# Edge accumulation in PSUM: per-tile start flags instead of ScalarE clears, a coverage check on the slot windows, and retuned product placement

A Trainium2 kernel in raw Bass, reviewed for correctness before it was run.

## The reference

~~~python
import numpy as np
import jax
import jax.numpy as jnp
def _softmax(x, axis=-1):
    return jax.nn.softmax(x, axis=axis)
def _gelu(x):
    return jax.nn.gelu(x, approximate=True)
def _silu(x):
    return jax.nn.silu(x)
def _sigmoid(x):
    return jax.nn.sigmoid(x)
def _layernorm(x, axis=-1, eps=1e-05):
    m = jnp.mean(x, axis=axis, keepdims=True)
    v = jnp.var(x, axis=axis, keepdims=True)
    return (x - m) / jnp.sqrt(v + eps)
def _scatter_add(tgt, idx, src, axis=0):
    return tgt.at[idx].add(src)
def _segment_sum(src, seg, n):
    return jax.ops.segment_sum(src, seg, n)
kernel_name = 'mk_gnn_preln_d2_gnn_r8_6b447d'
def setup_inputs(seed: int=0):
    np.random.seed(seed)
    _w = jnp.asarray
    def _rec_inputs():
        import jax
        import jax.numpy as jnp
        _gk = jax.random.key(seed)
        x = -6.415e-05 + 1 * jax.random.normal(jax.random.fold_in(_gk, 1), (1250, 512), jnp.float32)
        src = jax.random.randint(jax.random.fold_in(_gk, 2), (40000,), 0, 1250, jnp.int32)
        dst = jnp.minimum((1250 * jax.random.uniform(jax.random.fold_in(_gk, 3), (40000,)) ** 2.0).astype(jnp.int32), 9999)
        _o = jnp.argsort(dst, stable=True)
        src = src[_o]
        dst = dst[_o]
        edge_type_32 = jax.random.randint(jax.random.fold_in(_gk, 13), (40000,), 0, 32, jnp.int32)
        edge_weight1 = jax.random.uniform(jax.random.fold_in(_gk, 14), (40000, 1), jnp.float32, 0.0, 0.999996)
        return (x, src, dst, edge_type_32, edge_weight1)
    x, src, dst, edge_type_32, edge_weight1 = _rec_inputs()
    def _L0_gnn_setup():
        import jax, jax.numpy as jnp
        import numpy as np
        N_NODES = 2500
        N_EDGES = 40000
        IN_FEAT = 512
        OUT_FEAT = 512
        NUM_RELS = 32
        NUM_BASES = 8
        key = jax.random.key(seed)
        ks = jax.random.split(key, 8)
        x = jax.random.normal(ks[0], (N_NODES, IN_FEAT), dtype=jnp.float32)
        bases = jax.random.normal(ks[1], (NUM_BASES, IN_FEAT, OUT_FEAT), dtype=jnp.float32) * (1.0 / np.sqrt(IN_FEAT))
        w_comp = jax.random.normal(ks[2], (NUM_RELS, NUM_BASES), dtype=jnp.float32) * (1.0 / np.sqrt(NUM_BASES))
        h_bias = jnp.zeros((OUT_FEAT,), dtype=jnp.float32)
        norm = jax.random.uniform(ks[3], (N_EDGES, 1), dtype=jnp.float32)
        src = jax.random.randint(ks[4], (N_EDGES,), 0, N_NODES, dtype=jnp.int32)
        dst = jax.random.randint(ks[5], (N_EDGES,), 0, N_NODES, dtype=jnp.int32)
        etype = jnp.sort(jax.random.randint(ks[6], (N_EDGES,), 0, NUM_RELS, dtype=jnp.int32))
        return {'x': x, 'bases': bases, 'w_comp': w_comp, 'h_bias': h_bias, 'norm': norm, 'src': src, 'dst': dst, 'etype': etype}
    _L0_gnn_all = _L0_gnn_setup()
    _L0_gnn_in = {k: v for k, v in _L0_gnn_all.items() if k in ('bases', 'w_comp', 'h_bias')}
    del _L0_gnn_all
    def _L1_gnn_setup():
        import jax, jax.numpy as jnp
        import numpy as np
        N_NODES = 6250
        N_EDGES = 50000
        IN_DIM = 512
        OUT_DIM = 512
        key = jax.random.key(seed)
        k1, k2, k3, k4 = jax.random.split(key, 4)
        x = jax.random.normal(k1, (N_NODES, IN_DIM), dtype=jnp.float32)
        edge_index = jax.random.randint(k2, (2, N_EDGES), 0, N_NODES, dtype=jnp.int64)
        W = jax.random.normal(k3, (OUT_DIM, IN_DIM), dtype=jnp.float32) / np.sqrt(IN_DIM)
        b = jax.random.normal(k4, (OUT_DIM,), dtype=jnp.float32) * 0.01
        return {'x': x, 'edge_index': edge_index, 'W': W, 'b': b}
    _L1_gnn_all = _L1_gnn_setup()
    _L1_gnn_in = {k: v for k, v in _L1_gnn_all.items() if k in ('W', 'b')}
    del _L1_gnn_all
    return {'x': x, 'src': src, 'dst': dst, 'edge_type_32': edge_type_32, 'edge_weight1': edge_weight1, 'L0_gnn_bases': _L0_gnn_in['bases'], 'L0_gnn_w_comp': _L0_gnn_in['w_comp'], 'L0_gnn_h_bias': _L0_gnn_in['h_bias'], 'L1_gnn_W': _L1_gnn_in['W'], 'L1_gnn_b': _L1_gnn_in['b']}
def reference(x, src, dst, edge_type_32, edge_weight1, L0_gnn_bases, L0_gnn_w_comp, L0_gnn_h_bias, L1_gnn_W, L1_gnn_b):
    import jax
    import jax.numpy as jnp
    def _L0_gnn_ref(x, bases, w_comp, h_bias, norm, src, dst, etype):
        import jax, jax.numpy as jnp
        import numpy as np
        N_NODES = 2500
        N_EDGES = 40000
        IN_FEAT = 512
        OUT_FEAT = 512
        NUM_RELS = 32
        NUM_BASES = 8
        n_nodes = x.shape[0]
        weight = jnp.einsum('rb,bio->rio', w_comp, bases)
        h_rel = jnp.einsum('ni,rio->rno', x, weight)
        msg = h_rel[etype, src] * norm
        out = jax.ops.segment_sum(msg, dst, num_segments=n_nodes)
        out = out + h_bias
        return out
    def _L1_gnn_ref(x, edge_index, W, b):
        import jax, jax.numpy as jnp
        import numpy as np
        N_NODES = 6250
        N_EDGES = 50000
        IN_DIM = 512
        OUT_DIM = 512
        n = x.shape[0]
        loops = jnp.arange(n, dtype=edge_index.dtype)
        row = jnp.concatenate([edge_index[0], loops])
        col = jnp.concatenate([edge_index[1], loops])
        deg = jax.ops.segment_sum(jnp.ones(row.shape[0], dtype=x.dtype), row, num_segments=n)
        dis = jax.lax.rsqrt(deg)
        norm = dis[row] * dis[col]
        h = x @ W.T + b
        out = jax.ops.segment_sum(norm[:, None] * h[row], col, num_segments=n)
        return jax.nn.relu(out)
    edge_index = jnp.stack([src, dst])
    h = jnp.maximum(_layernorm(x, axis=-1), 0.0)
    x = x + _L0_gnn_ref(h, L0_gnn_bases, L0_gnn_w_comp, L0_gnn_h_bias, edge_weight1, src, dst, edge_type_32)
    h = jnp.maximum(_layernorm(x, axis=-1), 0.0)
    x = x + _L1_gnn_ref(h, edge_index, L1_gnn_W, L1_gnn_b)
    return x
_drawn_inputs = setup_inputs
def setup_inputs(seed=0):
    import zlib
    import numpy as np
    out = dict(_drawn_inputs(seed))
    spreads = {'L0_gnn_h_bias': (0.0, 0.269)}
    factors = {'L1_gnn_b': 8.0}
    for name, (base, spread) in spreads.items():
        noise = np.random.default_rng([zlib.crc32(name.encode()), seed]).standard_normal(out[name].shape)
        drawn = base * np.exp(spread * noise) if base else spread * noise
        out[name] = jnp.asarray(drawn.astype(out[name].dtype))
    for name, factor in factors.items():
        out[name] = (out[name] * factor).astype(out[name].dtype)
    return out
~~~

## The kernel before

This version passed the check below.

Parts that the change does not touch are left out, as marked.

~~~python
import concourse.bass as bass
from concourse import mybir
from contextlib import ExitStack
import math
def gnn_kernel(nc, x, src, dst, etype, ew, bases, w_comp, h_bias, W1, b1, out):
    f32, bf16, f16 = mybir.dt.float32, mybir.dt.bfloat16, mybir.dt.float16
    i32, u32, u16 = mybir.dt.int32, mybir.dt.uint32, mybir.dt.uint16
    ALU = mybir.AluOpType
    ACT = mybir.ActivationFunctionType
    AX = mybir.AxisListType
    P = 128
    N, D = x.shape
    E = src.shape[0]
    R, NB = w_comp.shape
    FT = D // P
    NT = -(-N // P)
    XROWS = [min(P, N - P * i) for i in range(NT)]
    EP, EC = 125, E // 125
    assert EP * EC == E
    ECUT = [(0, 112), (112, EP)]
    PAD_DST = float(1 << 20)
    EPS = 1e-5
    HUP = 2.0 ** 11
    ZDOWN = 2.0 ** -27
    FAC = 4096.0
    TN = 64
    HA = NT // 2
    NTI = 2 * NT
    PORDER = [5, 4, 6, 9, 3, 7, 2, 8, 1, 0]
    PAIR = [(2 * p, NTI - 1 - 2 * p) for p in range(NT)]
    PAIR_OF = [t // 2 if t % 2 == 0 else (NTI - 1 - t) // 2 for t in range(NTI)]
    TORDER = [t for p in PORDER for t in sorted(PAIR[p])]
    TROWS = [min(TN, N - TN * t) for t in range(NTI)]
    ROWS = [TN + TROWS[b] for a, b in PAIR]
    assert all(TROWS[a] == TN for a, b in PAIR)
    COL = [0] * NT
# ... lines 37 to 45 left out
    SLOTS = [-(-int(E * share(i) + 2.0 * math.sqrt(E * share(i) * (1 - share(i)))) // P) for i in TORDER]
    WIN = [min(TN, 3 + math.ceil(1.2 * P * 2 * math.sqrt(N * min(TN * (i + 1), N)) / E)) for i in TORDER]
    S0 = [sum(SLOTS[:r]) for r in range(NTI)]
    SL = sum(SLOTS)
    LAST = [S0[r] + SLOTS[r] - 1 for r in range(NTI)]
    TILE_AT = [r for r in range(NTI) for _ in range(SLOTS[r])]
    C0 = -(-SL // P)
    SLP = C0 * P
    REP = 14
    WMAX = max(WIN)
    UN = 8
    ROW = 2 * D + P
    BQ = 4
    BATCHES = [(s, min(BQ, S0[r] + SLOTS[r] - s), r) for r in range(NTI) for s in range(S0[r], S0[r] + SLOTS[r], BQ)]
    BATCH_AT = [n for n, (s, k, r) in enumerate(BATCHES) for _ in range(k)]
    SRING = 3
    WPACK, WBITS, WLOAD = 4, 6, 6
    assert TN <= 1 << WBITS
    VB = 8
    VN = SLP // VB
    NVAL = -(-SL // VB)
    VEARLY = 3
    SLV = NVAL * VB
    rec_d = nc.dram_tensor("edge_records", [E + P, 4], f32, kind="Internal").ap()
    tab0_d = nc.dram_tensor("rows_layer0", [N, ROW], f16, kind="Internal").ap()
    xbase_d = nc.dram_tensor("x_base", [N, D], f32, kind="Internal").ap()
    x1_d = nc.dram_tensor("x_layer1", [N, D], f32, kind="Internal").ap()
    cext_d = nc.dram_tensor("counts_any_order", [2, P, NT * N], f16, kind="Internal").ap()
    ctx = ExitStack()
    with ctx:
        def sb(name, shape, dt):
            return ctx.enter_context(nc.sbuf_tensor(name, shape, dt))
        def sem(name):
            return ctx.enter_context(nc.semaphore(name))
# ... lines 80 to 89 left out
        C = room_c[:, :].bitcast(f16).rearrange("p (a d) -> p a d", a=NT)
# ... lines 91 to 130 left out
        SQ_EW, SQ_WC, SQ_W, SQ_B, SQ_BASE, NSQ = 0, 1, 2, 3, 4, 4 + NB
# ... lines 132 to 135 left out
        SC_V, SC_W, SC_U, SC_BASE, NSC = range(5)
# ... lines 137 to 153 left out
        TZ = 5
# ... lines 155 to 181 left out
        squares = val[:, :, :].rearrange("p t b -> p (t b)")
        junk = squares[:, SLV * NB - FT * D // 2:].bitcast(bf16)
        take_v = carve(squares[:, 0:SLV * NB - FT * D // 2], VEARLY * VB * NB)
        side_f, tile_f = take_v(f32, SLV), take_v(f32, SLV)
        tile_s = take_v(u32, SLV)
        take_g = carve(gath_flat.bitcast(f32))
        viol = take_g(f32, EC)[0:EP, :]
        rec_w = take_g(f32, EC * 4)
        rec = rec_w[0:EP, :].rearrange("p (c k) -> p c k", k=4)
        row_f, same, pack_f = rec_w[0:1, 0:SLP], rec_w[0:1, SLP:2 * SLP], rec_w[0:1, 2 * SLP:2 * SLP + SLP // WPACK]
        take_g = carve(gath_flat.bitcast(f32), 5 * ROW // 2)
        win_c, valid, dloc_f, code_f = (take_g(f32, SLV) for _ in range(4))
        have, ok3 = take_g(f32, 1), take_g(f32, 3)
        ok = take_g(f32, 1)
        PS = ctx.enter_context(nc.psum_tensor("PS", [P, 8, D], f32))
        CB, PB, MB, IB = 4, 5, 6, 7
        iota_n = PS[:, IB, 0:P]
        def table_of(i):
            return table_z[0:XROWS[i], i, :, :] if i < TZ else table_c[0:XROWS[i], i - TZ, :, :]
        def zbank(f):
            return PS[:, f, :].rearrange("p (b n) -> p b n", n=TN)
        NV = 20
        STEPS = [[] for _ in range(SL + NV)]
        PROD = [[] for _ in range(SL + NV)]
        NM = 3 * NB * FT
        SQ_SETUP, SC_AT, BS_AT, WT_AT = 3, 11, 15, 38
# ... lines 208 to 215 left out
        STEPS[SC_AT].append(("largest", 0))
        STEPS[SC_AT + 2].append(("scale", 0))
        for f in range(FT):
            STEPS[WT_AT + f].append(("wt", f))
        for v in range(VEARLY, NVAL):
            STEPS[VB * v - 22].append(("types", v))
            STEPS[VB * v - 19].append(("look", v))
        STEPS[SL + 1].append(("deg", 0))
        def place_products():
            GATHER, LAND, FREE, READY, RESERVE, FIRST = 5.8, 12.0, 26.0, 15.0, 26, 34
            def edge_units(s):
                return 12 * (NB * WIN[TILE_AT[s]] / D + 0.02) + 0.4
            t_pe = t_g = 0.0
            t_done, t_free, t_ready, t_last = [], 0.0, {}, 0.0
            extra = [0.0] * (SL + NV)
            q = m = 0
            ends = {}
            for s in range(SL):
                r = TILE_AT[s]
                t_g = max(t_g, t_done[s - UN] + 2.0 if s >= UN else 0.0) + GATHER
                t_pe = max(t_pe, t_g + LAND, t_free if s == S0[r] else 0.0) + edge_units(s)
                t_done.append(t_pe)
# ... lines 238 to 299 left out
        VEND = max(s for s, ss in enumerate(STEPS) if ss or PROD[s]) + 1
        SHARED = []
# ... lines 302 to 322 left out
        s_xbase = sem("s_xbase")
        s_ohlt = sem("s_ohlt")
        s_cntmm = sem("s_cntmm")
        s_offs = sem("s_offs")
        s_padr = sem("s_padr")
        s_loc = sem("s_loc")
        s_slotmm = sem("s_slotmm")
        s_tr = sem("s_tr")
        s_have = sem("s_have")
        s_okmm = sem("s_okmm")
        s_flag = sem("s_flag")
        s_srcs = sem("s_srcs")
        s_cols = sem("s_cols")
        s_sq0 = sem("s_sq0")
        s_zero_sq = sem("s_zero_sq")
        s_sqt = [sem("s_sqt0"), sem("s_sqt1")]
        s_sqd = [sem("s_sqd0"), sem("s_sqd1")]
        s_sqall = [sem("s_sqall0"), sem("s_sqall1")]
        s_sqread = sem("s_sqread")
# ... lines 342 to 353 left out
        s_valf = sem("s_valf")
        s_valhi = sem("s_valhi")
        s_val = sem("s_val")
        s_gathered = [sem(f"s_gathered{k}") for k in range(UN)]
        s_used = sem("s_used")
        s_mask = sem("s_mask")
        s_sel = sem("s_sel")
        s_hi = sem("s_hi")
        s_lo = sem("s_lo")
        s_zero = sem("s_zero")
        s_ci = sem("s_ci")
        s_cand = sem("s_cand")
        s_cst = sem("s_cst")
        s_own = sem("s_own")
        s_degp = sem("s_degp")
        s_deg = sem("s_deg")
        s_prod = sem("s_prod")
        s_sqb = sem("s_sqb")
        s_bhi = sem("s_bhi")
# ... lines 373 to 420 left out
        def shared_free(eng, use):
# ... lines 422 to 435 left out
            else:
                eng.wait_ge(s_sqread, 1 if kind == "first" else 2)
        UHOME = {PORDER[q]: (zt_words[0][:, D * q:D * (q + 1)] if q < 8 else
                             gath_flat[:, 2 * D * (q - 8):2 * D * (q - 7)].bitcast(f32)) for q in range(NT)}
# ... lines 440 to 466 left out
        FBANK = [(0, 1, 2, 3, 4, 5, 6, 7)[j % 8] for j in range(NT)]
        BEGUN = 5
# ... lines 469 to 545 left out
        def _(pool):
# ... lines 547 to 551 left out
            g.memset(past[:, 1:2], PAD_DST).then_inc(s_rec, 1)
            for r, i in enumerate(TORDER):
                before = TORDER[r - 1] if r else None
                g.memset(start_v[:, r:r + 1], float(S0[r]))
                g.memset(d_base[:, r:r + 1], float(TN * i - (TN * before if r else 0)))
                g.memset(d_win[:, r:r + 1], float(WIN[r] - (WIN[r - 1] if r else 0)))
            for r in range(NTI):
                last = g.memset(win_c[:, S0[r]:S0[r] + SLOTS[r] if r + 1 < NTI else SLV], float(WIN[r]))
            last.then_inc(s_iota, 1)
            pool.wait_ge(s_rec_out, 48)
            pool.wait_ge(s_offs, 1)
            for c in range(C0):
                pool.indirect_dma_start(
                    out=padr[:, c, :, :].rearrange("p e k -> p (e k)"), out_offset=None, in_=rec_d[:, :],
                    in_offset=bass.IndirectOffsetOnAxis(ap=offs[:, c:c + 1], axis=0)).then_inc(s_padr, 16)
            pool.wait_ge(s_tab0, 16 * (NT + 3))
            pool.wait_ge(s_flag, 1)
            any_order = pool.value_load(flag[0:1, 0:1], min_val=0, max_val=1)
            with pool.If(any_order > 0):
# ... lines 571 to 581 left out
            def gather(s):
                if s >= UN:
                    pool.wait_ge(s_used, s - UN + 1)
                pool.indirect_dma_start(
                    out=gath[:, s % UN, :], out_offset=None, in_=tab0_d[:, :],
                    in_offset=bass.IndirectOffsetOnAxis(ap=srcs[:, s:s + 1], axis=0)).then_inc(s_gathered[s % UN], 16)
            pool.wait_ge(s_srcs, 1)
            for s in range(SL):
# ... lines 590 to 593 left out
        def _(act):
# ... lines 595 to 613 left out
            for lo, hi in ECUT:
                act.dma_start(rec_d[0:E, :].rearrange("(p c) k -> p (c k)", p=EP)[lo:hi, :], rec_w[lo:hi, :]).then_inc(s_rec_out, 16)
            act.dma_start(rec_d[E:E + P, :], past).then_inc(s_rec_out, 16)
            act.wait_ge(s_zero_sq, 1)
# ... lines 618 to 632 left out
            def val_hi(v):
                act.wait_ge(s_valf, v + 1)
                a.copy(val_parts[:, VB * v:VB * (v + 1), :, 1], val_f[:, v % 2, :, :]).then_inc(s_valhi, 1)
            def clear(bank, done):
                a.copy(PS[:, bank, :], zeros[:, 0:1].to_broadcast([P, D])).then_inc(done, 1)
            def squares_of(n):
                if n < NB:
# ... lines 640 to 644 left out
                if n:
                    act.wait_ge(s_sqb, n)
                a.activation(junk, t, ACT.Square, accum_out=sq[:, k:k + 1]).then_inc(s_sqb, 1)
            for v in range(VEARLY):
                val_hi(v)
            act.wait_ge(s_sqt[0], 1)
            for n in range(SQ_SETUP):
                squares_of(n)
            act.wait_ge(s_flag, 1)
            for bank in range(FT + 1):
                clear(bank, s_zero)
            any_order = act.value_load(flag[0:1, 0:1], min_val=0, max_val=1)
            with act.If(any_order > 0):
                with act.Fori(0, EC) as j:
                    for h in range(2):
                        act.wait_ge(s_any_z, j * 2 + (h + 1))
                        act.nop(nofuse=True)
                        for f in range(FT):
                            a.copy(any_zt[:, f, :, TN * h:TN * (h + 1)], zbank(f)).then_inc(s_any_zc, 1)
                    act.wait_ge(s_any_p, j + 1)
                    act.nop(nofuse=True)
                    a.copy(any_msg, PS[0:EP, PB, :]).then_inc(s_any_msg, 1)
                act.wait_ge(s_any_xi, 1)
                for bank in range(FT):
                    clear(bank, s_any_zero)
                act.wait_ge(s_any_out, 96 * NT)
            act.wait_ge(s_tab0, 16 * (NT + 3))
            act.dma_start(w_in, W1.rearrange("(c p) i -> p c i", p=P)).then_inc(s_win, 16)
            def flush(r):
                i, q, h = TORDER[r], r // 2, TORDER[r] % 2
                n, at = TROWS[i], tile_col(i)
                if r % 2 == 0 and q >= 2:
                    act.wait_ge(s_prod, q - 1)
                if r == 2:
                    act.wait_ge(s_blo, NB)
                act.wait_ge(s_used, LAST[r] + 1)
                for f in range(FT):
                    a.activation(zt[q % 2][:, 0, f, :, TN * h:TN * (h + 1)], zbank(f), ACT.Copy, scale=ZDOWN).then_inc(s_hi, 1)
                for f in range(FT):
                    act.wait_ge(s_lo, FT * r + f + 1)
                    clear(f, s_zero)
                act.wait_ge(s_ci, r + 1)
                clear(CB, s_zero)
                act.wait_ge(s_cand, r + 1)
                for k in range(2):
                    a.copy(C[:, HA * k:HA * (k + 1), at:at + n],
                           c_i[:, k, :].rearrange("p (a d) -> p a d", d=TN)[:, :, 0:n]).then_inc(s_cst, 1)
            def split_base(n):
                if n == 0:
                    act.wait_ge(s_scaled, 1)
                if n >= 2:
                    act.wait_ge(s_blo, n - 1)
# ... lines 697 to 754 left out
        def _(dve):
# ... lines 756 to 771 left out
            link(v.tensor_copy(part_f[:, :], part_i))
            v.tensor_scalar(ident[:, :], iota_f[:, :], part_f[:, :], None, ALU.is_equal).then_inc(s_ident, 1)
            for s in range(2):
                for h in range(2):
                    there = slice(TN * h, TN * (h + 1))
                    v.tensor_scalar(ident_fac[there, s, :], iota_f[there, :], part_f[there, :], 1.0 if s == h else FAC,
                                    ALU.is_equal, ALU.mult).then_inc(s_ident_fac, 1)
            v.tensor_scalar(iota_n, iota_f[:, :], 1.0, None, ALU.add)
            dve.wait_ge(s_edst, 32)
            link(v.tensor_scalar(t_i, e_dst, TN.bit_length() - 1, None, ALU.logical_shift_right))
            link(v.tensor_copy(ga, t_i))
            for r, i in enumerate(TORDER):
                v.tensor_scalar(oh_lt[:, r, :], ga, float(i), None, ALU.is_lt).then_inc(s_ohlt, 1)
            dve.wait_ge(s_iota, 4)
            for c in range(C0):
# ... lines 787 to 816 left out
            dve.wait_ge(s_wc, 64)
            v.tensor_reduce(sq[:, SQ_WC:SQ_WC + 1], wc, AX.X, ALU.max, apply_absolute_value=True).then_inc(s_sq0, 1)
            dve.wait_ge(s_sd0, 1)
            link(v.reciprocal(rstd[:, :], rstd[:, :]))
# ... lines 821 to 830 left out
            for c in range(C0):
                v.tensor_scalar(padr[:, c, :, 1], padr[:, c, :, 1], bw_f[:, c:c + 1], None, ALU.subtract).then_inc(s_loc, 1)
            for c in range(C0):
                v.tensor_copy(typ16[:, c, :], padr[:, c, :, 2]).then_inc(s_loc, 1)
            def low(i):
                dve.wait_ge(s_h0hi, i + 1)
                t = table_of(i)
                v.tensor_tensor(t[:, 1, :], x_in[0:XROWS[i], i, :], t[:, 0, :], ALU.subtract).then_inc(s_h0lo, 1)
            def columns_max(n):
                dve.wait_ge(s_sqt[n], 1)
# ... lines 841 to 854 left out
            for s in range(3):
                part = wparts[:, s, :].rearrange("p (t b) -> p t b", b=NB)
                if s < 2:
                    link(v.tensor_copy(part, wblk))
                    link(v.tensor_tensor(wblk, wblk, part, ALU.subtract))
                else:
                    v.tensor_copy(part, wblk).then_inc(s_wparts, 1)
            dve.wait_ge(s_slotmm, 1)
            begins = PS[0:1, CB, 0:SLP].rearrange("p (g k) -> p g k", k=WPACK)
            link(v.tensor_copy(pack_f, begins[:, :, WPACK - 1]))
            for k in reversed(range(WPACK - 1)):
                there = pack_f if k else slots[0:1, :]
                link(v.scalar_tensor_tensor(there, pack_f, float(1 << WBITS), begins[:, :, k], ALU.mult, ALU.add))
            link(v.tensor_copy(row_f, PS[0:1, PB, 0:SLP]))
            low(0)
            v.tensor_tensor(same[:, 0:SL - REP], row_f[:, REP:SL], row_f[:, 0:SL - REP], ALU.is_equal)
            dve.wait_ge(s_tr, 1)
            link(v.tensor_copy(dloc_f, PS[:, 1, 0:SLV]))
            v.reduce_sum(same[:, SL:SL + 1], same[:, 0:SL - REP], AX.X)
            link(v.tensor_tensor(valid, dloc_f, win_c, ALU.is_lt))
            link(v.reduce_sum(have, valid[:, 0:SL], AX.X))
            v.tensor_scalar(have, have, -float(E) / P, None, ALU.add).then_inc(s_have, 1)
            dve.wait_ge(s_tr, 2)
            v.tensor_copy(srcs[:, :], PS[:, 2, 0:SLV]).then_inc(s_srcs, 1)
            def powers(lo, hi):
                bd, he, sc, us = (t[:, lo:hi] for t in (bound, half_e, scale_i, unscale_i))
                link(v.tensor_scalar(bd, bd, 1e-36, 1e36, ALU.max, ALU.min))
                link(v.tensor_scalar(he, bd.bitcast(i32), 23, None, ALU.logical_shift_right))
                link(v.tensor_scalar(he, he, 3.0, None, ALU.add))
                link(v.tensor_scalar(he, he, 1, None, ALU.logical_shift_right))
                v.tensor_scalar(sc, he, -1.0, 127.0 + 79.0, ALU.mult, ALU.add)
                link(v.tensor_scalar(us, he, 127.0 - 79.0, None, ALU.add))
                v.tensor_scalar(sc, sc, 23, None, ALU.logical_shift_left)
                link(v.tensor_scalar(us, us, 23, None, ALU.logical_shift_left))
            HH = 1.001 * D
# ... lines 890 to 893 left out
            link(v.tensor_tensor(bound[:, SC_V:SC_V + 1], sq_max[:, :], sq_max[:, :], ALU.mult))
            dve.wait_ge(s_okmm, 1)
            link(v.tensor_scalar(ok3, PS[:, 0, 0:3], 0.0, None, ALU.is_equal))
            link(v.tensor_reduce(ok, ok3, AX.X, ALU.min))
# ... lines 898 to 900 left out
            def one_hot_types(k):
# ... lines 902 to 904 left out
                v.tensor_scalar(oh_t[:, k % 2, :, :].rearrange("p j e -> p (j e)"), PS[:, MB, 0:VB // 4 * P], rel[:, :], None,
                                ALU.is_equal).then_inc(s_oht, 1)
            def values_full(k):
                dve.wait_ge(s_look, k + 1)
# ... lines 909 to 913 left out
            def values_low(k):
                hi, lo = (val_parts[:, VB * k:VB * (k + 1), :, s] for s in (1, 0))
                dve.wait_ge(s_valhi, k + 1)
                v.tensor_tensor(lo, val_f[:, k % 2, :, :], hi, ALU.subtract).then_inc(s_val, 1)
            low(1)
            one_hot_types(0)
# ... lines 920 to 947 left out
            def select(n):
# ... lines 949 to 957 left out
                v.tensor_tensor(mask, iota_n[:, 0:w].unsqueeze(1).to_broadcast([P, k, w]),
                                dloc[:, s:s + k].unsqueeze(2).to_broadcast([P, k, w]), ALU.is_equal).then_inc(s_mask, 1)
                v.tensor_tensor(oh_ad[:, there, 0:k, 0:HA * w],
                                iota_n[:, 0:HA * w].unsqueeze(1).to_broadcast([P, k, HA * w]),
# ... lines 962 to 974 left out
            with dve.If(any_order > 0):
# ... lines 976 to 982 left out
                with dve.Fori(0, EC) as j:
# ... lines 984 to 994 left out
                    for i in range(NT):
                        for h, t in enumerate(PAIR[i]):
                            there, k = slice(TN * h, TN * (h + 1)), COL[i] // P
                            v.tensor_scalar(any_s[:, i, there], iota_f[0:EP, 0:TN], float(TN * t), any_srcf, ALU.add, ALU.is_equal)
                            last = v.tensor_scalar(any_d[:, k, there], iota_f[0:EP, 0:TN], float(TN * t), any_dstf, ALU.add,
                                                   ALU.is_equal)
                    last.then_inc(s_any_v, 1)
                    dve.wait_ge(s_any_v, j * 8 + 8)
                    for h in range(2):
                        if h:
                            dve.wait_ge(s_any_z, j * 2 + 1)
                        v.scalar_tensor_tensor(
                            any_sel, iota_n[0:EP, 0:TN].unsqueeze(1).to_broadcast([EP, NB, TN]), any_own[0:EP, h:h + 1],
                            any_val.unsqueeze(2).to_broadcast([EP, NB, TN]), ALU.is_equal, ALU.mult).then_inc(s_any_sel, 1)
                    for i in range(NT):
                        r = ROWS[i]
# ... lines 1011 to 1017 left out
                    dve.wait_ge(s_any_ca, j * NT + NT)
                v.reduce_sum(any_deg, any_c, AX.X).then_inc(s_any_xi, 1)
                dve.wait_ge(s_any_xi, 1)
                v.tensor_copy(deg[:, :], any_deg)
# ... lines 1022 to 1025 left out
                for i in range(NT):
# ... lines 1027 to 1030 left out
                    dve.wait_ge(s_any_fin, NT + 2 * i + 1)
                    v.tensor_tensor(any_stage, any_c[:, i, :], any_stage, ALU.subtract).then_inc(s_any_fin, 1)
                dve.wait_ge(s_any_out, 96 * NT)
            def flush(r):
                i, q, h = TORDER[r], r // 2, TORDER[r] % 2
                for f in range(FT):
                    hi, lo = (zt[q % 2][:, s, f, :, TN * h:TN * (h + 1)] for s in range(2))
                    dve.wait_ge(s_hi, FT * r + f + 1)
                    v.scalar_tensor_tensor(lo, zbank(f), ZDOWN, hi, ALU.mult, ALU.subtract).then_inc(s_lo, 1)
                if r:
                    dve.wait_ge(s_cst, 2 * r)
                v.tensor_copy(c_i[:, 0, :], PS[:, CB, 0:HA * TN]).then_inc(s_ci, 1)
                dve.wait_ge(s_ci, r + 1)
                v.tensor_scalar(c_i[:, 1, :], c_i[:, 0, :], int(FAC).bit_length() - 1, None, ALU.logical_shift_right)
                v.tensor_scalar(c_i[:, 0, :], c_i[:, 0, :], int(FAC) - 1, None, ALU.bitwise_and).then_inc(s_cand, 1)
            def own(r):
# ... lines 1047 to 1053 left out
                if r:
                    dve.wait_ge(s_deg, r)
                v.reduce_sum(deg_p[:, :], C[:, :, col:col + n], AX.X).then_inc(s_degp, 1)
                dve.wait_ge(s_degp, r + 1)
                v.tensor_tensor(deg[:, :], deg[:, :], deg_p[:, :], ALU.add).then_inc(s_deg, 1)
# ... lines 1059 to 1069 left out
            def split_base(n):
                dve.wait_ge(s_bhi, n + 1)
                v.scalar_tensor_tensor(base_hl[:, n, 1, :, :], base_in[:, n + 2, :, :], scale[:, SC_BASE:SC_BASE + 1],
                                       base_hl[:, n, 0, :, :], ALU.mult, ALU.subtract).then_inc(s_blo, 1)
            def split_w(f):
                dve.wait_ge(s_whi, f + 1)
                v.scalar_tensor_tensor(w1t[:, 1, f, :], PS[:, MB, :], scale[:, SC_W:SC_W + 1], w1t[:, 0, f, :],
                                       ALU.mult, ALU.subtract).then_inc(s_wlo, 1)
            def layer1(q):
                r = ROWS[PORDER[q]]
# ... lines 1080 to 1096 left out
            def turned(q):
# ... lines 1098 to 1100 left out
                v.tensor_tensor(lo, PS[:, MB, :].rearrange("p (f n) -> p f n", f=FT)[:, :, 0:r], hi,
                                ALU.subtract).then_inc(s_hlo, 1)
            def add_b(q):
                i = PORDER[q]
# ... lines 1105 to 1108 left out
            def degrees():
                dve.wait_ge(s_deg, NTI)
                v.tensor_scalar(deg[:, :], deg[:, :], 1.0, None, ALU.max).then_inc(s_degsum, 1)
                dve.wait_ge(s_sqrt, 1)
# ... lines 1113 to 1116 left out
            def scaled_u(q):
# ... lines 1118 to 1120 left out
                v.scalar_tensor_tensor(u_part(i, 1)[0:r, :], u_t[0:r, i, :], dis_up[0:r, i:i + 1], u_part(i, 0)[0:r, :],
                                       ALU.mult, ALU.subtract).then_inc(s_uev, 1)
            for s in range(VEND):
                while (sent < len(BATCHES) and BATCHES[sent][0] <= s + 8
# ... lines 1125 to 1167 left out
        def _(pe):
            mm, tr = nc.tensor.matmul, nc.tensor.transpose
            pe.wait_ge(s_ohlt, NTI)
            pe.wait_ge(s_ident, 1)
            for j in range(EC // 20):
                last = mm(PS[:, 0, 0:NTI * 20], ones_b[0:EP, :], oh_lt[:, :, 20 * j:20 * (j + 1)], start=(j == 0),
                          stop=(j == EC // 20 - 1))
            last.then_inc(s_cntmm, 1)
            def columns_of(n):
                tr(PS[0:NSQ, MB, 0:P], sq[:, :], ident[:, :]).then_inc(s_sqt[n], 1)
            def largest(n):
                pe.wait_ge(s_sqd[n], 1)
                mm(PS[:, MB, 0:NSQ], ones[0:NSQ, :], sq_diag[0:NSQ, :], start=True, stop=True).then_inc(s_sqall[n], 1)
            pe.wait_ge(s_sq0, 2)
            columns_of(0)
            pe.wait_ge(s_loc, 2 * C0)
            for c in range(C0):
                mm(PS[0:1, CB, P * c:P * (c + 1)], w_f[:, c:c + 1], ident[:, :], start=True, stop=True)
                last = mm(PS[0:1, PB, P * c:P * (c + 1)], low_f[:, c:c + 1], ident[:, :], start=True, stop=True)
            last.then_inc(s_slotmm, 1)
            for bank, field in ((1, 1), (2, 0), (3, 3)):
                for c in range(C0):
                    last = tr(PS[:, bank, P * c:P * (c + 1)], padr[:, c, :, field], ident[:, :])
                last.then_inc(s_tr, 1)
            largest(0)
            pe.wait_ge(s_have, 1)
            mm(PS[:, 0, 0:1], ones[:, :], have, start=True, stop=True)
            mm(PS[:, 0, 1:2], ones[0:EP, :], viol_s, start=True, stop=True)
            mm(PS[:, 0, 2:3], ones[0:1, :], same[:, SL:SL + 1], start=True, stop=True).then_inc(s_okmm, 1)
            def types(k):
                shared_free(pe, ("types", k))
                for j in range(VB // 4):
                    for t in range(4):
                        s = VB * k + 4 * j + t
                        last = mm(PS[R * t:R * (t + 1), MB, P * j:P * (j + 1)], ident_b[:, s % P:s % P + 1].to_broadcast([P, R]),
                                  typ16[:, s // P, :], start=True, stop=True)
                last.then_inc(s_types, 1)
            def look(k):
                shared_free(pe, ("look", k))
                for j in range(VB // 4):
                    for s in range(3):
                        last = mm(PS[:, MB, 4 * NB * j:4 * NB * (j + 1)], oh_t[:, k % 2, j, :], wparts[:, s, :],
                                  start=(s == 0), stop=(s == 2))
                last.then_inc(s_look, 1)
            pe.wait_ge(s_wparts, 1)
            for k in range(VEARLY):
                types(k)
                look(k)
            pe.wait_ge(s_flag, 1)
            any_order = pe.value_load(flag[0:1, 0:1], min_val=0, max_val=1)
            with pe.If(any_order > 0):
                pe.wait_ge(s_zero, FT + 1)
                for n in range(NB):
                    pe.wait_ge(s_bin[n], 16)
                with pe.Fori(0, EC) as j:
                    for h in range(2):
                        pe.wait_ge(s_any_sel, j * 2 + (h + 1))
                        pe.nop(nofuse=True)
                        if h:
                            pe.wait_ge(s_any_zc, j * (2 * FT) + FT)
                            pe.nop(nofuse=True)
                        for f in range(FT):
                            last = mm(PS[:, f, :], any_h[:, P * f:P * (f + 1)], any_sel.rearrange("p b n -> p (b n)"),
                                      start=True, stop=True)
                        last.then_inc(s_any_z, 1)
                    pe.wait_ge(s_any_zc, j * (2 * FT) + 2 * FT)
                    pe.nop(nofuse=True)
                    for b in range(NB):
                        for f in range(FT):
                            last = mm(PS[0:EP, PB, :], any_zt[:, f, b, 0:EP], base_in[:, b + 2, f, :],
                                      start=(b == f == 0), stop=(b == NB - 1 and f == FT - 1))
                    last.then_inc(s_any_p, 1)
                    pe.wait_ge(s_any_msg, j + 1)
                    pe.nop(nofuse=True)
                    for i in range(NT):
                        if i:
                            pe.wait_ge(s_any_xa, j * NT + i)
                            pe.nop(nofuse=True)
                        mm(PS[0:ROWS[i], MB, :], any_d[:, COL[i] // P, 0:ROWS[i]], any_msg, start=True, stop=True).then_inc(s_any_x, 1)
                    for i in range(NT):
                        if i:
                            pe.wait_ge(s_any_ca, j * NT + i)
                            pe.nop(nofuse=True)
                        for k in range(3):
                            n = min(D, N - D * k)
                            last = mm(PS[:, k, 0:n], any_s[:, i, :], any_d.rearrange("p a d -> p (a d)")[:, D * k:D * k + n],
                                      start=True, stop=True)
                        last.then_inc(s_any_c, 1)
                    pe.wait_ge(s_any_xa, j * NT + NT)
                    pe.nop(nofuse=True)
                    pe.wait_ge(s_any_ca, j * NT + NT)
                    pe.nop(nofuse=True)
                pe.wait_ge(s_any_zero, FT)
            window = {}
            def slot_windows(s):
                lo = s // WPACK
                k = min(WLOAD, LAST[TILE_AT[s]] // WPACK + 1 - lo)
                words = nc.values_load_multi_w_load_instructions(
                    slots[0:1, lo:lo + k], engines=bass.OrderedEngineSet([pe.engine]), min_val=0,
                    max_val=(1 << WPACK * WBITS) - 1, skip_runtime_bounds_check_because="a word of WPACK begins")[1]
                for n in range(WPACK * lo, min(WPACK * (lo + k), SL)):
                    begin = words[n // WPACK - lo] // (1 << WBITS * (n % WPACK)) % (1 << WBITS)
                    window[n] = begin.with_bounds(min_val=0, max_val=TN - WIN[TILE_AT[n]])
            def edges(s, at):
                r = TILE_AT[s]
                n, w = BATCH_AT[s], WIN[r]
                here, k = n % SRING, s - BATCHES[n][0]
                pe.wait_ge(s_gathered[s % UN], 16 * (s // UN + 1))
                if k == 0:
                    pe.wait_ge(s_sel, n + 1)
                if s == S0[r]:
                    pe.wait_ge(s_zero, (FT + 1) * (r + 1))
                for f in range(FT):
                    there = zbank(f)[:, :, bass.ds(at, w)]
                    for t, u in ((0, 1), (0, 0), (1, 1)):
                        mm(there, gath[:, s % UN, D * t + P * f:D * t + P * (f + 1)], sel_parts[:, here, k, 0:NB * w, u],
                           start=False, stop=True, skip_group_check=True)
                there = PS[:, CB, 0:HA * TN].rearrange("p (a n) -> p a n", n=TN)[:, :, bass.ds(at, w)]
                mm(there, oh_r[:, s % UN, :], oh_ad[:, here, k, 0:HA * w], start=False, stop=True,
                   skip_group_check=True).then_inc(s_used, 1)
            def product(q, lo, hi):
                r = ROWS[PORDER[q]]
                if lo == 0:
                    pe.wait_ge(s_lo, FT * (2 * q + 2))
                    if q == 0:
                        pe.wait_ge(s_blo, NB)
                    else:
                        pe.wait_ge(s_x1, q)
                for m in range(lo, hi):
# ... lines 1297 to 1299 left out
                if hi == NM:
                    last.then_inc(s_prod, 1)
            def turn(q):
                r = ROWS[PORDER[q]]
                shared_free(pe, ("turn", q))
                pe.wait_ge(s_h1, q + 1)
                for f in range(FT):
                    last = tr(PS[:, MB, P * f:P * f + r], h_t[0:r, P * f:P * (f + 1)], ident[0:r, 0:r])
                last.then_inc(s_htr, 1)
            def project(q):
                r = ROWS[PORDER[q]]
# ... lines 1311 to 1314 left out
                for f in range(FT):
                    for s, t in ((0, 0), (0, 1), (1, 0)):
                        last = mm(PS[0:r, MB, :], hT_t[:, s, f, 0:r], w1t[:, t, f, :],
                                  start=(f == s == t == 0), stop=(f == FT - 1 and s == 1))
                last.then_inc(s_u, 1)
            def turn_w(f):
                shared_free(pe, ("wt", f))
                for c in range(FT):
                    last = tr(PS[:, MB, P * c:P * (c + 1)], w_in[:, c, P * f:P * (f + 1)], ident[:, :])
                last.then_inc(s_wtr, 1)
            slot_windows(0)
            for s in range(VEND):
# ... lines 1327 to 1370 left out
                            one(q, t, C)
                with pe.If(any_order > 0):
                    pe.wait_ge(s_cext, 32)
                    for q in qs:
                        for t in range(2):
                            for k in range(2):
                                one(q, t, k)
                if qs[-1] == NT - 1:
                    one(NT - 1, 1, C).then_inc(s_fin, 1)
            pe.wait_ge(s_zero, (FT + 1) * (NTI + 1))
            pe.wait_ge(s_own, NTI)
            early = list(range(NT - 1))
            begun = 0
            for step in (turn, project, None):
                if step is not None:
                    step(NT - 1)
                for _ in range(2 if step is not None else 1):
                    if begun < BEGUN:
                        gcn(begun, early)
# ... lines 1390 to 1392 left out
_INS = ['x', 'src', 'dst', 'edge_type_32', 'edge_weight1', 'L0_gnn_bases', 'L0_gnn_w_comp', 'L0_gnn_h_bias',
        'L1_gnn_W', 'L1_gnn_b']
def kernel(**inputs):
# ... lines 1396 to 1401 left out
    for name in _INS:
        a = _np.ascontiguousarray(inputs[name])
        arrays[f"in_{name}_dram"] = a
        args.append(nc.dram_tensor(f"in_{name}_dram", a.shape, _mybir.dt.from_np(a.dtype), kind="ExternalInput").ap())
    shape = inputs["x"].shape
    args.append(nc.dram_tensor("out_0_dram", shape, _mybir.dt.float32, kind="ExternalOutput").ap())
# ... lines 1408 to 1411 left out
~~~

## The change

The edge loop used to rely on ScalarE copying zeros into four accumulator banks and the count bank before every node tile. This version drops those copies: the first slot's first matmul into each bank carries `start`, so later windows overwrite untouched columns and add to touched ones. That requires the windows of a tile to cover all its columns, so VectorE checks on the device that slot begins leave no gap, and any gap joins the existing test that selects the any-order path. Because the banks come free sooner, the product placement model gets smaller `FREE` and `RESERVE` values.

~~~diff
--- before.py
+++ after.py
@@ -187,13 +187,19 @@
         take_g = carve(gath_flat.bitcast(f32))
         viol = take_g(f32, EC)[0:EP, :]
         rec_w = take_g(f32, EC * 4)
         rec = rec_w[0:EP, :].rearrange("p (c k) -> p c k", k=4)
-        row_f, same, pack_f = rec_w[0:1, 0:SLP], rec_w[0:1, SLP:2 * SLP], rec_w[0:1, 2 * SLP:2 * SLP + SLP // WPACK]
+        NSAME = SL - REP
+        row_f, same, pack_f = rec_w[0:1, 0:SLP], rec_w[0:1, SLP:3 * SLP], rec_w[0:1, 3 * SLP:3 * SLP + SLP // WPACK]
+        hops = same[:, NSAME:NSAME + SL + 1]
+        bad = same[:, 2 * SLP - 1:]
+        assert NSAME + SL + 1 < 2 * SLP
         take_g = carve(gath_flat.bitcast(f32), 5 * ROW // 2)
         win_c, valid, dloc_f, code_f = (take_g(f32, SLV) for _ in range(4))
         have, ok3 = take_g(f32, 1), take_g(f32, 3)
         ok = take_g(f32, 1)
+        gap_max = take_g(f32, SL)[0:1, :]
+        assert all(TROWS[i] == TN for i in TORDER[:-1])
         PS = ctx.enter_context(nc.psum_tensor("PS", [P, 8, D], f32))
         CB, PB, MB, IB = 4, 5, 6, 7
         iota_n = PS[:, IB, 0:P]
         def table_of(i):
@@ -221,9 +227,9 @@
             STEPS[VB * v - 22].append(("types", v))
             STEPS[VB * v - 19].append(("look", v))
         STEPS[SL + 1].append(("deg", 0))
         def place_products():
-            GATHER, LAND, FREE, READY, RESERVE, FIRST = 5.8, 12.0, 26.0, 15.0, 26, 34
+            GATHER, LAND, FREE, READY, RESERVE, FIRST = 5.8, 12.0, 14.0, 15.0, 14, 34
             def edge_units(s):
                 return 12 * (NB * WIN[TILE_AT[s]] / D + 0.02) + 0.4
             t_pe = t_g = 0.0
             t_done, t_free, t_ready, t_last = [], 0.0, {}, 0.0
@@ -328,8 +334,9 @@
         s_loc = sem("s_loc")
         s_slotmm = sem("s_slotmm")
         s_tr = sem("s_tr")
         s_have = sem("s_have")
+        s_gap = sem("s_gap")
         s_okmm = sem("s_okmm")
         s_flag = sem("s_flag")
         s_srcs = sem("s_srcs")
         s_cols = sem("s_cols")
@@ -359,9 +366,8 @@
         s_mask = sem("s_mask")
         s_sel = sem("s_sel")
         s_hi = sem("s_hi")
         s_lo = sem("s_lo")
-        s_zero = sem("s_zero")
         s_ci = sem("s_ci")
         s_cand = sem("s_cand")
         s_cst = sem("s_cst")
         s_own = sem("s_own")
@@ -557,8 +563,13 @@
                 g.memset(d_win[:, r:r + 1], float(WIN[r] - (WIN[r - 1] if r else 0)))
             for r in range(NTI):
                 last = g.memset(win_c[:, S0[r]:S0[r] + SLOTS[r] if r + 1 < NTI else SLV], float(WIN[r]))
             last.then_inc(s_iota, 1)
+            for r in range(NTI):
+                g.memset(gap_max[:, S0[r]:LAST[r] + 1], float(WIN[r]))
+            for r in range(NTI):
+                last = g.memset(gap_max[:, LAST[r]:LAST[r] + 1], float(WIN[r] - TN if r + 1 < NTI else TN - TROWS[TORDER[r]]))
+            last.then_inc(s_gap, 1)
             pool.wait_ge(s_rec_out, 48)
             pool.wait_ge(s_offs, 1)
             for c in range(C0):
                 pool.indirect_dma_start(
@@ -650,10 +661,8 @@
             act.wait_ge(s_sqt[0], 1)
             for n in range(SQ_SETUP):
                 squares_of(n)
             act.wait_ge(s_flag, 1)
-            for bank in range(FT + 1):
-                clear(bank, s_zero)
             any_order = act.value_load(flag[0:1, 0:1], min_val=0, max_val=1)
             with act.If(any_order > 0):
                 with act.Fori(0, EC) as j:
                     for h in range(2):
@@ -664,9 +673,9 @@
                     act.wait_ge(s_any_p, j + 1)
                     act.nop(nofuse=True)
                     a.copy(any_msg, PS[0:EP, PB, :]).then_inc(s_any_msg, 1)
                 act.wait_ge(s_any_xi, 1)
-                for bank in range(FT):
+                for bank in range(FT + 1):
                     clear(bank, s_any_zero)
                 act.wait_ge(s_any_out, 96 * NT)
             act.wait_ge(s_tab0, 16 * (NT + 3))
             act.dma_start(w_in, W1.rearrange("(c p) i -> p c i", p=P)).then_inc(s_win, 16)
@@ -679,13 +688,8 @@
                     act.wait_ge(s_blo, NB)
                 act.wait_ge(s_used, LAST[r] + 1)
                 for f in range(FT):
                     a.activation(zt[q % 2][:, 0, f, :, TN * h:TN * (h + 1)], zbank(f), ACT.Copy, scale=ZDOWN).then_inc(s_hi, 1)
-                for f in range(FT):
-                    act.wait_ge(s_lo, FT * r + f + 1)
-                    clear(f, s_zero)
-                act.wait_ge(s_ci, r + 1)
-                clear(CB, s_zero)
                 act.wait_ge(s_cand, r + 1)
                 for k in range(2):
                     a.copy(C[:, HA * k:HA * (k + 1), at:at + n],
                            c_i[:, k, :].rearrange("p (a d) -> p a d", d=TN)[:, :, 0:n]).then_inc(s_cst, 1)
@@ -866,17 +870,22 @@
                 there = pack_f if k else slots[0:1, :]
                 link(v.scalar_tensor_tensor(there, pack_f, float(1 << WBITS), begins[:, :, k], ALU.mult, ALU.add))
             link(v.tensor_copy(row_f, PS[0:1, PB, 0:SLP]))
             low(0)
-            v.tensor_tensor(same[:, 0:SL - REP], row_f[:, REP:SL], row_f[:, 0:SL - REP], ALU.is_equal)
+            v.tensor_tensor(same[:, 0:NSAME], row_f[:, REP:SL], row_f[:, 0:NSAME], ALU.is_equal)
             dve.wait_ge(s_tr, 1)
             link(v.tensor_copy(dloc_f, PS[:, 1, 0:SLV]))
-            v.reduce_sum(same[:, SL:SL + 1], same[:, 0:SL - REP], AX.X)
             link(v.tensor_tensor(valid, dloc_f, win_c, ALU.is_lt))
             link(v.reduce_sum(have, valid[:, 0:SL], AX.X))
             v.tensor_scalar(have, have, -float(E) / P, None, ALU.add).then_inc(s_have, 1)
             dve.wait_ge(s_tr, 2)
             v.tensor_copy(srcs[:, :], PS[:, 2, 0:SLV]).then_inc(s_srcs, 1)
+            begin = PS[0:1, CB, 0:SL + 1]
+            dve.wait_ge(s_gap, 1)
+            v.tensor_copy(hops[:, SL:SL + 1], begin[:, 0:1])
+            link(v.tensor_tensor(hops[:, 0:SL], begin[:, 1:SL + 1], gap_max, ALU.subtract))
+            link(v.tensor_tensor(hops[:, 0:SL], hops[:, 0:SL], begin[:, 0:SL], ALU.is_gt))
+            v.reduce_sum(bad, same[:, 0:NSAME + SL + 1], AX.X).then_inc(s_have, 1)
             def powers(lo, hi):
                 bd, he, sc, us = (t[:, lo:hi] for t in (bound, half_e, scale_i, unscale_i))
                 link(v.tensor_scalar(bd, bd, 1e-36, 1e36, ALU.max, ALU.min))
                 link(v.tensor_scalar(he, bd.bitcast(i32), 23, None, ALU.logical_shift_right))
@@ -1189,12 +1198,12 @@
                 for c in range(C0):
                     last = tr(PS[:, bank, P * c:P * (c + 1)], padr[:, c, :, field], ident[:, :])
                 last.then_inc(s_tr, 1)
             largest(0)
-            pe.wait_ge(s_have, 1)
+            pe.wait_ge(s_have, 2)
             mm(PS[:, 0, 0:1], ones[:, :], have, start=True, stop=True)
             mm(PS[:, 0, 1:2], ones[0:EP, :], viol_s, start=True, stop=True)
-            mm(PS[:, 0, 2:3], ones[0:1, :], same[:, SL:SL + 1], start=True, stop=True).then_inc(s_okmm, 1)
+            mm(PS[:, 0, 2:3], ones[0:1, :], bad, start=True, stop=True).then_inc(s_okmm, 1)
             def types(k):
                 shared_free(pe, ("types", k))
                 for j in range(VB // 4):
                     for t in range(4):
@@ -1215,9 +1224,8 @@
                 look(k)
             pe.wait_ge(s_flag, 1)
             any_order = pe.value_load(flag[0:1, 0:1], min_val=0, max_val=1)
             with pe.If(any_order > 0):
-                pe.wait_ge(s_zero, FT + 1)
                 for n in range(NB):
                     pe.wait_ge(s_bin[n], 16)
                 with pe.Fori(0, EC) as j:
                     for h in range(2):
@@ -1256,9 +1264,9 @@
                     pe.wait_ge(s_any_xa, j * NT + NT)
                     pe.nop(nofuse=True)
                     pe.wait_ge(s_any_ca, j * NT + NT)
                     pe.nop(nofuse=True)
-                pe.wait_ge(s_any_zero, FT)
+                pe.wait_ge(s_any_zero, FT + 1)
             window = {}
             def slot_windows(s):
                 lo = s // WPACK
                 k = min(WLOAD, LAST[TILE_AT[s]] // WPACK + 1 - lo)
@@ -1274,17 +1282,20 @@
                 here, k = n % SRING, s - BATCHES[n][0]
                 pe.wait_ge(s_gathered[s % UN], 16 * (s // UN + 1))
                 if k == 0:
                     pe.wait_ge(s_sel, n + 1)
-                if s == S0[r]:
-                    pe.wait_ge(s_zero, (FT + 1) * (r + 1))
+                first = s == S0[r]
                 for f in range(FT):
                     there = zbank(f)[:, :, bass.ds(at, w)]
+                    if first and r:
+                        pe.wait_ge(s_lo, FT * (r - 1) + f + 1)
                     for t, u in ((0, 1), (0, 0), (1, 1)):
                         mm(there, gath[:, s % UN, D * t + P * f:D * t + P * (f + 1)], sel_parts[:, here, k, 0:NB * w, u],
-                           start=False, stop=True, skip_group_check=True)
+                           start=first and t == 0 and u == 1, stop=True, skip_group_check=True)
                 there = PS[:, CB, 0:HA * TN].rearrange("p (a n) -> p a n", n=TN)[:, :, bass.ds(at, w)]
-                mm(there, oh_r[:, s % UN, :], oh_ad[:, here, k, 0:HA * w], start=False, stop=True,
+                if first and r:
+                    pe.wait_ge(s_ci, r)
+                mm(there, oh_r[:, s % UN, :], oh_ad[:, here, k, 0:HA * w], start=first, stop=True,
                    skip_group_check=True).then_inc(s_used, 1)
             def product(q, lo, hi):
                 r = ROWS[PORDER[q]]
                 if lo == 0:
@@ -1376,9 +1387,10 @@
                             for k in range(2):
                                 one(q, t, k)
                 if qs[-1] == NT - 1:
                     one(NT - 1, 1, C).then_inc(s_fin, 1)
-            pe.wait_ge(s_zero, (FT + 1) * (NTI + 1))
+            pe.wait_ge(s_lo, FT * NTI)
+            pe.wait_ge(s_ci, NTI)
             pe.wait_ge(s_own, NTI)
             early = list(range(NT - 1))
             begun = 0
             for step in (turn, project, None):
~~~

## The check

The check is the build for the chip, then a run in the instruction-level simulator with its race detector on. The run must end, and the outputs must be finite and agree with the reference within bounds. The ways it can end:

A. it passes
B. a data race: two accesses to the same memory (SBUF, PSUM or DRAM) that nothing orders, a PSUM bank conflict among them
C. a semaphore race: a wait that different increments can meet, or an increment or clear that is not ordered with a wait and can change what the wait sees
D. deadlock or hang: instructions wait on each other for ever, whether the build finds the cycle, the simulator stops, or the run times out
E. NaN or inf turns up in an output or on the way
F. wrong values: finite, but they differ from the reference by more than the check allows
G. a read of memory that was never written or still holds another tile's data, or an access out of bounds
H. the build refuses the kernel: no space, an operand or instruction that the hardware rules do not allow, or a check of the builder such as low-precision accumulation
I. the chip stops the program with an error

## The review, before the run

**Start flags.** The Trainium skill's PSUM page says a first matmul clears the written bits of the whole 2 KiB bank over the quadrants it writes, leaving the data. Each output spans 128 partitions and stays in one bank. Only the `(0, 1)` term of slot `S0[r]` has `start`; the other two terms cover the same columns and add. Bank CB has one matmul per slot, with `start=first`. Nothing else lives in CB, since the old clear zeroed all of it.

**Coverage.** Inside a tile, a hop above `WIN` is bad. At a tile's end the limit `WIN - TN` forces the last begin to `TN - WIN` and the next to 0. `hops[:, SL]` tests the first begin. Tile 19 comes last and has 34 rows with WIN 13. If the slot after it clamps to 51, the limit of 30 demands a begin of at least 21, which covers row 34. Columns past the last window hold finite data from tile 0, and the C copy takes only `0:n`. Reading bytes whose bits were cleared already happens in `PS[:, 0, 0:3]`.

For tile 19, about 548 edges are expected in five slots. At 512 or fewer, the fifth slot would be empty and open a gap, which selects the any-order path. That path now clears all `FT + 1` banks, and PE waits for `FT + 1`.

**Bank reuse.** PE waits `s_lo >= FT*(r-1)+f+1` before bank f. VectorE's `lo` follows `s_hi`, so both readers are finished. CB waits `s_ci >= r`, one increment per tile. The tail waits `FT*NTI` and `NTI`, the exact totals. For tile 0, the setup reads precede `s_flag`, or `s_sel` for the first slot. ScalarE still waits `s_cand`, which comes after `lo` and `c_i`.

**Setup semaphores.** `s_have` gets two VectorE increments, and PE waits for 2 before writing bank 0. VectorE needs `s_tr` 2 and `s_gap` first. PE issues its transposes before that wait, and Pool reaches `s_gap` without waiting on VectorE. No cycle appears.

**Space.** By the square-root distribution SL is about 335, SLP 384 and SLV 336.
- `rec_w` needs 3·384+96 = 1248 of 1280 words.
- `same` uses 321+336 = 657 of 768 words, so `bad` at index 767 is separate.
- The second carve needs 4·336+5+335 = 1684 of 1728 words.
- `begin` reads 336 of 384 written columns.

Gathers reuse these bytes only after `s_flag`. The record DMA has read `rec_w` before VectorE overwrites it.

**VectorE operands.** Each new `tensor_tensor` has one PSUM input and one SBUF input. The dependent steps are separated by `link`. `same` is complete before the final reduction.

**Pool overwrite.** The second gap loop rewrites element `LAST[r]` without a wait. Both writes come from one in-order engine and lie on partition 0, hence one core, twenty instructions apart. A strict detector could object to this. ScalarE's own wait on `s_sqb` before reusing `junk` hints at caution about such overwrites, so this is a real though small doubt.

**Placement.** `FREE` and `RESERVE` move products between slots. Product q-2 must precede the first slot of tile 2q+1, because `flush` waits `s_prod`. That dependency existed before, and the shared-bank order appears to be derived from the resulting steps, though that code is not shown. `FREE` is now below `READY`, but that only changes a time estimate.

**Numerics.** The begins are small exact integers. Starting from overwrite rather than zero gives the same sums.

Least trusted: the overlapping `gap_max` memsets, then the unseen placement code.

A 0.80, B 0.07, C 0.01, D 0.04, E 0.01, F 0.03, G 0.02, H 0.02, I 0.00
Forecast: A.

## The result

The version failed with a data race.

~~~text
RaceCondition: Single-core race (core 0)
WRITE(gath) without proper synchronization with prior op WRITE(gath) which is Pool instruction #90, but this WRITE is only synchronized with Pool instructions through #8.
Prior Instruction I-474 :  PL Memset out=[dt.float32@gath_set+4229:[[4608, 1], [1, 13]]] mode=Const constant=1092616192 
Current Instruction I-494 :  PL Memset out=[dt.float32@gath_set+4241:[[4608, 1], [1, 1]]] mode=Const constant=3260547072 
~~~

## The repair

A later version passed the same check. Against the failing version:

~~~diff
--- before.py
+++ after.py
@@ -559,19 +559,19 @@
             for r, i in enumerate(TORDER):
                 before = TORDER[r - 1] if r else None
                 g.memset(start_v[:, r:r + 1], float(S0[r]))
                 g.memset(d_base[:, r:r + 1], float(TN * i - (TN * before if r else 0)))
                 g.memset(d_win[:, r:r + 1], float(WIN[r] - (WIN[r - 1] if r else 0)))
             for r in range(NTI):
                 last = g.memset(win_c[:, S0[r]:S0[r] + SLOTS[r] if r + 1 < NTI else SLV], float(WIN[r]))
             last.then_inc(s_iota, 1)
             for r in range(NTI):
-                g.memset(gap_max[:, S0[r]:LAST[r] + 1], float(WIN[r]))
+                g.memset(gap_max[:, S0[r]:LAST[r]], float(WIN[r]))
             for r in range(NTI):
                 last = g.memset(gap_max[:, LAST[r]:LAST[r] + 1], float(WIN[r] - TN if r + 1 < NTI else TN - TROWS[TORDER[r]]))
             last.then_inc(s_gap, 1)
             pool.wait_ge(s_rec_out, 48)
             pool.wait_ge(s_offs, 1)
             for c in range(C0):
                 pool.indirect_dma_start(
                     out=padr[:, c, :, :].rearrange("p e k -> p (e k)"), out_offset=None, in_=rec_d[:, :],
                     in_offset=bass.IndirectOffsetOnAxis(ap=offs[:, c:c + 1], axis=0)).then_inc(s_padr, 16)
~~~

## Why

**The fault.** Two Pool loops write the same words of `gap_max`. The first is `g.memset(gap_max[:, S0[r]:LAST[r] + 1], float(WIN[r]))`, which includes the word at `LAST[r]`. The second is `last = g.memset(gap_max[:, LAST[r]:LAST[r] + 1], ...)`, which writes that word again with another value. Between the loops there is no `pool.wait_ge`. The first loop's memsets also carry no `then_inc`, so nothing could be waited on. All twenty tiles overlap in this way, by one word each.

**Decoding the message.** NT is ⌈1250/128⌉ = 10, so NTI is 20. I-474 and I-494 are 20 apart, which is the distance between the same `r` in the two loops.

The trip is `r = 0`:
- `gap_max` starts after 5·1152/2 = 2880 words, then 4·SLV + 1 + 3 + 1 words. With SLV = 336 that is 2880 + 1349 = 4229, the offset of the prior write. `S0[0]` is 0. `carve` is not printed, but the sum fits packing without padding.
- `TORDER[0]` is tile 9. Its WIN is 3 + ⌈6.87⌉ = 10. The prior constant 1092616192 is 0x41200000, which is 10.0.
- The prior write covers 13 words, 4229 to 4241. Thirteen is also what the square-root distribution gives for tile 9.
- The current write covers one word, 4241, with 3260547072 = 0xC2580000 = -54.0. That is `WIN[r] - TN` = 10 − 64.

So the first trip of the second loop rewrites the last word of the first trip's range. It is the first overlap in code order, and the detector stops there.

"Only synchronized with Pool instructions through #8" says that Pool's waits have established completion of its own work only that far, while the earlier memset is #90. Program order on Pool did not count as synchronization between these two memsets. From the `past` memset to the first gap memset there are 60 memsets for `start_v`, `d_base` and `d_win`, 20 for `win_c`, and then the gap memset itself, with no wait printed among them. What sets the bound at #8 lies partly in lines left out, and the evidence does not settle it.

**The repair.** One line changes: the first loop now ends at `LAST[r]` instead of `LAST[r] + 1`. It writes `S0[r]` to `LAST[r] - 1`, and the second loop writes only `LAST[r]`. The ranges are disjoint, and each of the SL words is now written exactly once with the intended value. This cures the fault and does not merely silence the check, because no word of `gap_max` depends on the order of these two loops any more. A Pool wait between the loops, on an increment by the first loop's memsets, would be another way (not run).

Nothing else in the printed repair differs. The `start` flags, the removed clears, the wider coverage check, the `s_have` count of 2 and the changed `FREE` and `RESERVE` all stand in the version that passed. None of them caused this failure.

## On a chip

Harm on a chip is not shown: `gap_max` lies on partition 0, so one Q7 core makes both writes, and the Trainium skill's GPSIMD Engine Reference documents its hazard only between different cores. That page does not promise that two unsynchronized writes by one core land in order either. By the code, if they landed reversed, `LAST[r]` of tile 9 would hold 10 instead of -54, and an uncovered tile end could go unflagged.

## The review in hindsight

The review found the exact place and even called it "Least trusted: the overlapping `gap_max` memsets", but gave B 0.07 and forecast A.

The step that went wrong is "Both writes come from one in-order engine and lie on partition 0, hence one core, twenty instructions apart." The facts in it are right, but they were weighed as nearly enough to satisfy the race detector, although the next sentence allowed that a strict one could object. The check judges synchronization, and the text shows no wait between the two loops, however many instructions lie between.

The code's own habit pointed to the answer. ScalarE runs `act.wait_ge(s_sqb, n)` on its own increments before it writes `junk` again, which is the same pattern of one engine overwriting its own output. VectorE runs `dve.wait_ge(s_ci, r + 1)` after its own copy. The review cited the first of these and read it as "caution". The neighbouring `win_c` loop writes disjoint ranges and needs no wait.

The checks of start flags, coverage, semaphore totals and carve space agree with the later pass, and its estimate of SLV = 336 fits the reported offset.

## What to carry to other kernels

When new code fills a range and then patches some elements of it, intersect the two index ranges before asking about order. If they share a word, look for a wait on the first write's completion, even when both instructions sit on the same engine and many instructions apart. In the run above the race detector did not accept program order as that wait. Making the ranges disjoint removed the race without any new semaphore.
